# Mamba scan, mixture of experts, latent attention and feed-forward layers, fp32

A Trainium2 kernel in Tile, and a series of changes to it. Each change is traced through the code, then its result is given.

The kernel runs four batches through a state-space stage, an eight-expert stage with a feed-forward layer, a causal attention stage and a last feed-forward layer. In the first stage `scan(b)` loops over 16 states and advances the generator `front(b + 1)` between them, so that the next batch is prepared while VectorE scans and TensorE sums the states into `yp`. In the attention stage `maxima` finds each query's causal maximum, `exps` forms the weights for key blocks in PSUM and SBUF, and `weigh` multiplies them by the values into `po`, with one extra column per head for the denominator. Tiles come from pools whose tags share a fixed number of slots, and the semaphores between engines are generated from the reads and writes of those tiles. Each stage opens its own pools, while `const`, `keep` and `small` stay open throughout.

## The inputs

The reference program's inputs, by name, type and shape:

~~~text
L0_attn_a_hidden_states: float32 [4, 512, 128]
L0_attn_a_rms1_w: float32 [128]
L0_attn_a_rms2_w: float32 [128]
L0_attn_a_in_proj_w: float32 [128, 512]
L0_attn_a_conv_w: float32 [256, 1, 4]
L0_attn_a_conv_b: float32 [256]
L0_attn_a_x_proj_w: float32 [256, 96]
L0_attn_a_dt_proj_w: float32 [64, 256]
L0_attn_a_dt_proj_b: float32 [256]
L0_attn_a_A_log: float32 [256, 16]
L0_attn_a_D_skip: float32 [256]
L0_attn_a_out_proj_w: float32 [256, 128]
L0_attn_a_router_w: float32 [128, 8]
L0_attn_a_Wg: float32 [8, 128, 512]
L0_attn_a_Wu: float32 [8, 128, 512]
L0_attn_a_Wd: float32 [8, 512, 128]
L0_attn_b_W_dq: float32 [64, 128]
L0_attn_b_W_uq: float32 [128, 64]
L0_attn_b_W_dkv: float32 [64, 128]
L0_attn_b_W_uk: float32 [128, 64]
L0_attn_b_W_uv: float32 [128, 64]
L0_attn_b_W_o: float32 [128, 128]
L0_ffn_w_gate: int32 [384, 128]
L0_ffn_w_up: int32 [384, 128]
L0_ffn_w_down: int32 [128, 384]
~~~

## The kernel

This version passes the check below.

~~~python
from contextlib import ExitStack
import concourse.bass as bass
import concourse.tile as tile
from concourse import mybir
from concourse.masks import make_identity
from concourse._compat import with_exitstack
F32 = mybir.dt.float32
I32 = mybir.dt.int32
AF = mybir.ActivationFunctionType
ALU = mybir.AluOpType
AX = mybir.AxisListType
PSUM = bass.MemoryType.PSUM
P = 128
B, L, C = 4, 512, 128
NT = L // P
EI, NS, KW, DTR = 256, 16, 4, 64
NE = EI // P
NEXP, FF = 8, 512
NFC = FF // P
HID = 384
NHC = HID // P
NH, HS, KVL = 16, 8, 64
NG = 4
EPS = 1e-5
BIG = 3.0e38
@with_exitstack
def block_kernel(ctx, tc, x, rms1_w, rms2_w, in_proj_w, conv_w, conv_b, x_proj_w,
                 dt_proj_w, dt_proj_b, A_log, D_skip, out_proj_w, router_w, Wg, Wu, Wd,
                 W_dq, W_dqT, W_uqT, W_dkvT, W_uk, W_uv, W_oT, w_gateT, w_upT, w_downT, out):
    nc = tc.nc
    const = ctx.enter_context(tc.tile_pool(name="const", bufs=1))
    keep = ctx.enter_context(tc.tile_pool(name="keep", bufs=B))
    small = ctx.enter_context(tc.tile_pool(name="small", bufs=4))
    xs = []
    for b in range(B):
        xt = keep.tile([P, NT, C], F32, tag="x", name=f"x{b}")
        nc.sync.dma_start(xt, x[b].rearrange("(t p) c -> p t c", p=P))
        xs.append(xt)
    def load(name, shape, src, eng=None, dt=F32):
        t = const.tile(shape, dt, tag=name, name=name)
        (eng or nc.sync).dma_start(t, src)
        return t
    def column(v, n):
        return v.rearrange("(c p o) -> p c o", p=P, o=1)
    r1w = load("r1w", [P, 1, 1], column(rms1_w, 1), nc.scalar)
    w_in = load("w_in", [P, 2 * EI], in_proj_w, nc.scalar)
    cw = load("cw", [P, NE, KW], conv_w.rearrange("(c p) o k -> p c (o k)", p=P), nc.scalar)
    cb = load("cb", [P, NE, 1], column(conv_b, NE), nc.scalar)
    w_xp = load("w_xp", [P, NE, DTR + 2 * NS], x_proj_w.rearrange("(c p) m -> p c m", p=P), nc.scalar)
    w_dt = load("w_dt", [DTR, EI], dt_proj_w, nc.scalar)
    dtb = load("dtb", [P, NE, 1], column(dt_proj_b, NE), nc.scalar)
    A = load("A", [P, NE, NS], A_log.rearrange("(c p) n -> p c n", p=P), nc.scalar)
    Dk = load("Dk", [P, NE, 1], column(D_skip, NE), nc.scalar)
    w_op = load("w_op", [P, NE, C], out_proj_w.rearrange("(c p) m -> p c m", p=P))
    r2w = load("r2w", [P, 1, 1], column(rms2_w, 1))
    w_rt = load("w_rt", [P, NEXP], router_w)
    wg_m = load("wg_m", [P, NEXP, FF], Wg.rearrange("e p f -> p e f"))
    wu_m = load("wu_m", [P, NEXP, FF], Wu.rearrange("e p f -> p e f"))
    wd_m = load("wd_m", [P, NEXP, NFC, C], Wd.rearrange("e (c p) m -> p e c m", p=P))
    ig = load("ig", [P, HID], w_gateT, dt=I32)
    iu = load("iu", [P, HID], w_upT, dt=I32)
    idn = load("idn", [P, NHC, C], w_downT.rearrange("(c p) m -> p c m", p=P), dt=I32)
    w_qk = const.tile([P, 2 * KVL], F32, tag="w_qk", name="w_qk")
    nc.sync.dma_start(w_qk[:, 0:KVL], W_dqT)
    nc.sync.dma_start(w_qk[:, KVL : 2 * KVL], W_dkvT)
    w_dq = load("w_dq", [KVL, C], W_dq)
    w_uq = load("w_uq", [KVL, C], W_uqT)
    w_uk = load("w_uk", [P, KVL], W_uk)
    w_uv = load("w_uv", [P, KVL], W_uv)
    w_o = load("w_o", [P, C], W_oT)
    ident = const.tile([P, P], F32, tag="ident", name="ident")
    make_identity(nc, ident)
    cmask = const.tile([P, L], F32, tag="cmask", name="cmask")
    nc.gpsimd.memset(cmask, 0.0)
    nc.gpsimd.affine_select(
        out=cmask[:, L - P : L], in_=cmask[:, L - P : L], pattern=[[-1, P]],
        compare_op=ALU.is_ge, fill=-BIG, base=0, channel_multiplier=1,
    )
    cmaskT = const.tile([P, P], F32, tag="cmaskT", name="cmaskT")
    nc.gpsimd.memset(cmaskT, 0.0)
    nc.gpsimd.affine_select(
        out=cmaskT, in_=cmaskT, pattern=[[1, P]],
        compare_op=ALU.is_ge, fill=-BIG, base=0, channel_multiplier=-1,
    )
    rank_i = const.tile([P, NEXP], I32, tag="rank_i", name="rank_i")
    nc.gpsimd.iota(rank_i, pattern=[[-1, NEXP]], base=NEXP, channel_multiplier=0)
    rank = const.tile([P, NEXP], F32, tag="rank", name="rank")
    nc.vector.tensor_copy(rank, rank_i)
    minus = const.tile([P, 1], F32, tag="minus", name="minus")
    nc.vector.tensor_reduce(
        minus, ident.rearrange("p (j r) -> p j r", r=32)[:, :, HS], AX.X, ALU.add, negate=True
    )
    def rsqrt(v, n):
        r = small.tile([P, n], F32, tag=f"rs{n}", name="rs_r")
        t = small.tile([P, n], F32, tag=f"rt{n}", name="rs_t")
        nc.vector.tensor_scalar(
            t.bitcast(I32), v.bitcast(I32), 1, None, ALU.logical_shift_right
        )
        nc.vector.tensor_scalar(
            r.bitcast(I32), t.bitcast(I32), -1.0, float(0x5F3759DF), ALU.mult, ALU.add
        )
        for _ in range(4):
            nc.vector.tensor_tensor(t, r, r, ALU.mult)
            nc.vector.scalar_tensor_tensor(t, t, -0.5, v, ALU.mult, ALU.mult)
            nc.vector.scalar_tensor_tensor(r, t, 1.5, r, ALU.add, ALU.mult)
        return r
    def moments(src, n=NT):
        mv = small.tile([P, NT, 2], F32, tag="mv", name="mv")
        st = small.tile([P, NT, 6], F32, tag="st", name="st")
        for t in range(NT):
            nc.vector.bn_stats(st[:, t, :], src[:, t, :])
        for t in range(NT):
            nc.vector.bn_aggr(mv[:, t, :], st[:, t, :])
        return mv
    def layernorm(dst, src):
        mv = moments(src)
        v = small.tile([P, NT], F32, tag="v", name="ln_v")
        nc.vector.tensor_scalar(v, mv[:, :, 1], EPS, None, ALU.add)
        r = rsqrt(v, NT)
        for t in range(NT):
            nc.vector.tensor_scalar(
                dst[:, t, :], src[:, t, :], mv[:, t, 0:1], r[:, t : t + 1], ALU.subtract, ALU.mult
            )
    def rmsnorm(dst, src):
        mv = moments(src)
        v = small.tile([P, NT], F32, tag="v", name="rms_v")
        nc.vector.tensor_tensor(v, mv[:, :, 0], mv[:, :, 0], ALU.mult)
        nc.vector.scalar_tensor_tensor(v, v, EPS, mv[:, :, 1], ALU.add, ALU.add)
        r = rsqrt(v, NT)
        for t in range(NT):
            nc.vector.tensor_scalar(dst[:, t, :], src[:, t, :], r[:, t : t + 1], None, ALU.mult)
    def transposed(ps, dst, src, scale=None):
        pt = ps.tile([P, L], F32, tag="mm", name="pt")
        for t in range(NT):
            nc.tensor.transpose(pt[:, t * P : (t + 1) * P], src[:, t, :], ident)
        if scale is None:
            nc.scalar.copy(dst, pt)
        else:
            nc.scalar.activation(dst, pt, AF.Copy, scale=scale)
    hsT = [keep.tile([P, L], F32, tag="hsT", name=f"hsT{b}") for b in range(B)]
    base = [keep.tile([P, NT, C], F32, tag="base", name=f"base{b}") for b in range(B)]
    gates = [keep.tile([P, NT, NEXP], F32, tag="gates", name=f"gates{b}") for b in range(B)]
    nc.scalar.activation(A, A, AF.Exp)
    nc.vector.tensor_scalar(A, A, -1.0, None, ALU.mult)
    with ExitStack() as first:
        w1 = first.enter_context(tc.tile_pool(name="s1", bufs=1))
        w2 = first.enter_context(tc.tile_pool(name="s2", bufs=2))
        w3 = first.enter_context(tc.tile_pool(name="s3", bufs=3))
        ps_b = first.enter_context(tc.tile_pool(name="ps_b", bufs=2, space=PSUM))
        ps_y = first.enter_context(tc.tile_pool(name="ps_y", bufs=1, space=PSUM))
        ps = first.enter_context(tc.tile_pool(name="ps_m", bufs=2, space=PSUM))
        h0, xi, sz, dbc, delta, du = {}, {}, {}, {}, {}, {}
        def front(b):
            h0[b] = h = w2.tile([P, NT, C], F32, tag="h0", name=f"h0_{b}")
            layernorm(h, xs[b])
            hn = w1.tile([P, NT, C], F32, tag="hn", name="hn")
            rmsnorm(hn, h)
            hT = w1.tile([P, L], F32, tag="hT", name="hT")
            transposed(ps, hT, hn, r1w[:, 0, :])
            xp = w1.tile([P, NE, L + KW - 1], F32, tag="xp", name="xp")
            nc.gpsimd.memset(xp[:, :, 0 : KW - 1], 0.0)
            sz[b] = w2.tile([P, NE, L], F32, tag="sz", name=f"sz_{b}")
            for m in range(2 * NE):
                pm = ps.tile([P, L], F32, tag="mm", name="pm")
                nc.tensor.matmul(pm, w_in[:, m * P : (m + 1) * P], hT, start=True, stop=True)
                nc.scalar.copy(xp[:, m, KW - 1 :] if m < NE else sz[b][:, m - NE, :], pm)
            yield
            xi[b] = w2.tile([P, NE, L], F32, tag="xi", name=f"xi_{b}")
            for e in range(NE):
                xc = xi[b][:, e, :]
                nc.vector.tensor_scalar(xc, xp[:, e, 0:L], cw[:, e, 0:1], None, ALU.mult)
                for k in range(1, KW):
                    nc.vector.scalar_tensor_tensor(
                        xc, xp[:, e, k : k + L], cw[:, e, k : k + 1], xc, ALU.mult, ALU.add
                    )
            yield
            for e in range(NE):
                xc = xi[b][:, e, :]
                nc.scalar.activation(xc, xc, AF.Silu, bias=cb[:, e, :])
            nc.scalar.activation(sz[b], sz[b], AF.Silu)
            pm = ps.tile([P, L], F32, tag="mm", name="pdbc")
            for e in range(NE):
                nc.tensor.matmul(
                    pm[: DTR + 2 * NS, :], w_xp[:, e, :], xi[b][:, e, :],
                    start=(e == 0), stop=(e == NE - 1),
                )
            dbc[b] = w2.tile([DTR + 2 * NS, L], F32, tag="dbc", name=f"dbc_{b}")
            nc.scalar.copy(dbc[b], pm[: DTR + 2 * NS, :])
            yield
            y = w1.tile([P, NE, L], F32, tag="sp_y", name="sp_y")
            r = w1.tile([P, NE, L], F32, tag="sp_r", name="sp_r")
            d = w1.tile([P, NE, L], F32, tag="sp_d", name="sp_d")
            delta[b] = dl = w2.tile([P, NE, L], F32, tag="delta", name=f"delta_{b}")
            for e in range(NE):
                pd = ps.tile([P, L], F32, tag="mm", name="pd")
                nc.tensor.matmul(
                    pd, w_dt[:, e * P : (e + 1) * P], dbc[b][0:DTR, :], start=True, stop=True
                )
                nc.scalar.activation(y[:, e, :], pd, AF.Abs, bias=dtb[:, e, :])
                nc.scalar.activation(r[:, e, :], pd, AF.Relu, bias=dtb[:, e, :])
            nc.scalar.activation(y, y, AF.Exp, scale=-1.0)
            nc.scalar.activation(dl, y, AF.Ln, bias=1.0)
            nc.vector.tensor_scalar(d, y, 1.0, -1.0, ALU.add, ALU.add)
            nc.gpsimd.tensor_tensor(d, y, d, ALU.subtract)
            nc.vector.tensor_tensor(dl, dl, d, ALU.add)
            nc.vector.tensor_tensor(dl, dl, r, ALU.add)
            du[b] = w2.tile([P, NE, L], F32, tag="du", name=f"du_{b}")
            nc.gpsimd.tensor_tensor(du[b], dl, xi[b], ALU.mult)
        def scan(b, ahead):
            yp = ps_y.tile([P, NE, L], F32, tag="yp", name="yp")
            def accumulate(n, hc):
                for e in range(NE):
                    nc.tensor.matmul(
                        yp[:, e, :], ident, hc[:, e, :], start=(n == 0), stop=(n == NS - 1)
                    )
            late = []
            for n in range(NS):
                pb = ps_b.tile([P, L], F32, tag="pb", name="pb")
                pc = ps_b.tile([P, L], F32, tag="pc", name="pc")
                for i, pp in ((n, pb), (NS + n, pc)):
                    nc.tensor.matmul(
                        pp,
                        ident[DTR : DTR + 2 * NS, DTR + i : DTR + i + 1].to_broadcast([2 * NS, P]),
                        dbc[b][DTR : DTR + 2 * NS, :], start=True, stop=True,
                    )
                da = w3.tile([P, NE, L], F32, tag="da", name="da")
                for e in range(NE):
                    nc.scalar.activation(da[:, e, :], delta[b][:, e, :], AF.Exp, scale=A[:, e, n : n + 1])
                cs = w3.tile([P, L], F32, tag="cs", name="cs", bufs=2)
                nc.scalar.copy(cs, pc)
                bx = w3.tile([P, NE, L], F32, tag="bx", name="bx", bufs=2)
                nc.vector.tensor_tensor(
                    bx, du[b], pb.unsqueeze(1).to_broadcast([P, NE, L]), ALU.mult
                )
                hst = w3.tile([P, NE, L], F32, tag="hst", name="hst", bufs=2)
                for e in range(NE):
                    nc.vector.tensor_tensor_scan(
                        hst[:, e, :], da[:, e, :], bx[:, e, :], 0.0, ALU.mult, ALU.add
                    )
                hc = w3.tile([P, NE, L], F32, tag="hc", name="hc")
                nc.gpsimd.tensor_tensor(
                    hc, hst, cs.unsqueeze(1).to_broadcast([P, NE, L]), ALU.mult
                )
                if n % 3 == 1:
                    next(ahead, None)
                late.append((n, hc))
                if len(late) > 1:
                    accumulate(*late.pop(0))
            accumulate(*late.pop(0))
            return yp
        def close(b, yp):
            y = w1.tile([P, NE, L], F32, tag="sp_y", name="y")
            for e in range(NE):
                nc.vector.scalar_tensor_tensor(
                    y[:, e, :], xi[b][:, e, :], Dk[:, e, :], yp[:, e, :], ALU.mult, ALU.add
                )
            nc.gpsimd.tensor_tensor(y, y, sz[b], ALU.mult)
            po = ps.tile([P, NT, C], F32, tag="mm", name="po")
            for t in range(NT):
                for e in range(NE):
                    nc.tensor.matmul(
                        po[:, t, :], y[:, e, t * P : (t + 1) * P], w_op[:, e, :],
                        start=(e == 0), stop=(e == NE - 1),
                    )
            h2 = w2.tile([P, NT, C], F32, tag="h2", name="h2")
            nc.vector.tensor_tensor(h2, h0[b], po, ALU.add)
            nc.gpsimd.tensor_tensor(base[b], xs[b], h2, ALU.add)
            hs = w1.tile([P, NT, C], F32, tag="hs", name="hs")
            rmsnorm(hs, h2)
            transposed(ps, hsT[b], hs, r2w[:, 0, :])
            route(b)
        def route(b):
            pl = ps.tile([P, NT, NEXP], F32, tag="mm", name="pl")
            for t in range(NT):
                nc.tensor.matmul(
                    pl[:, t, :], hsT[b][:, t * P : (t + 1) * P], w_rt, start=True, stop=True
                )
            def tmp(name, n=NEXP):
                return small.tile([P, NT, n], F32, tag=name, name=name)
            def wide(a):
                return a.to_broadcast([P, NT, NEXP])
            lg = tmp("lg")
            nc.vector.tensor_copy(lg, pl)
            best = tmp("best", 1)
            ez = tmp("ez")
            key = tmp("key")
            first = tmp("first", 1)
            sel = tmp("sel")
            hot = tmp("hot")
            ranks = rank.unsqueeze(1).to_broadcast([P, NT, NEXP])
            nc.vector.tensor_reduce(best[:, :, 0], lg, AX.X, ALU.max)
            nc.vector.tensor_tensor(ez, lg, wide(best), ALU.subtract)
            nc.scalar.activation(ez, ez, AF.Exp)
            for k, hit in enumerate((sel, hot)):
                if k:
                    nc.vector.tensor_reduce(best[:, :, 0], lg, AX.X, ALU.max)
                nc.vector.tensor_tensor(key, lg, wide(best), ALU.is_equal)
                nc.vector.tensor_tensor(key, key, ranks, ALU.mult)
                nc.vector.tensor_reduce(first[:, :, 0], key, AX.X, ALU.max)
                nc.vector.tensor_tensor(hit, key, wide(first), ALU.is_equal)
                if not k:
                    nc.vector.scalar_tensor_tensor(lg, hit, -BIG, lg, ALU.mult, ALU.add)
            nc.vector.tensor_tensor(sel, sel, hot, ALU.add)
            tot = tmp("tot", 1)
            nc.vector.tensor_reduce(tot[:, :, 0], ez, AX.X, ALU.add)
            nc.vector.reciprocal(tot, tot)
            nc.vector.tensor_tensor(ez, ez, sel, ALU.mult)
            nc.vector.tensor_tensor(gates[b], ez, wide(tot), ALU.mult)
        for _ in front(0):
            pass
        for b in range(B):
            close(b, scan(b, front(b + 1) if b + 1 < B else iter(())))
    fwg = const.tile([P, HID], F32, tag="fwg", name="fwg")
    fwu = const.tile([P, HID], F32, tag="fwu", name="fwu")
    fwd = const.tile([P, NHC, C], F32, tag="fwd", name="fwd")
    for to, of in ((fwg, ig), (fwu, iu), (fwd, idn)):
        nc.vector.tensor_scalar(to, of, 1.0 / 127.0, None, ALU.mult)
    def ffn(work, ps_g, ps_d, src, dst, b):
        xn = work.tile([P, NT, C], F32, tag="xn", name="xn")
        layernorm(xn, src)
        xT = work.tile([P, L], F32, tag="xT", name="xT")
        transposed(ps_d, xT, xn)
        yield
        hT = work.tile([P, NHC, L], F32, tag="fh", name="fh")
        for f in range(NHC):
            glu(work, ps_g, hT[:, f, :], fwg[:, f * P : (f + 1) * P], fwu[:, f * P : (f + 1) * P], xT)
        yield
        pd = ps_d.tile([P, NT, C], F32, tag="mm", name="fpd")
        for t in range(NT):
            for f in range(NHC):
                nc.tensor.matmul(
                    pd[:, t, :], hT[:, f, t * P : (t + 1) * P], fwd[:, f, :],
                    start=(f == 0), stop=(f == NHC - 1),
                )
        nc.vector.tensor_tensor(dst, src, pd, ALU.add)
    def glu(work, ps_g, dst, wg, wu, xT):
        pg = ps_g.tile([P, L], F32, tag="pg", name="pg")
        pu = ps_g.tile([P, L], F32, tag="pu", name="pu")
        nc.tensor.matmul(pg, wg, xT, start=True, stop=True)
        nc.tensor.matmul(pu, wu, xT, start=True, stop=True)
        sg = work.tile([P, L], F32, tag="sg", name="sg", bufs=3)
        nc.scalar.activation(sg, pg, AF.Silu)
        nc.vector.tensor_tensor(dst, sg, pu, ALU.mult)
    with ExitStack() as third:
        w2 = third.enter_context(tc.tile_pool(name="m2", bufs=2))
        ps_g = third.enter_context(tc.tile_pool(name="ps_g", bufs=2, space=PSUM))
        ps_d = third.enter_context(tc.tile_pool(name="ps_d", bufs=2, space=PSUM))
        def down(b, e, hT):
            pd = ps_d.tile([P, NT, C], F32, tag="mm", name="mpd")
            for t in range(NT):
                for f in range(NFC):
                    nc.tensor.matmul(
                        pd[:, t, :], hT[:, f, t * P : (t + 1) * P], wd_m[:, e, f, :],
                        start=(f == 0), stop=(f == NFC - 1),
                    )
            ye = w2.tile([P, NT, C], F32, tag="ye", name="ye")
            nc.vector.tensor_tensor(
                ye, gates[b][:, :, e : e + 1].to_broadcast([P, NT, C]), pd, ALU.mult
            )
            nc.gpsimd.tensor_tensor(base[b], base[b], ye, ALU.add)
        late = []
        feed = None
        for b in range(B):
            for e in range(NEXP):
                hT = w2.tile([P, NFC, L], F32, tag="mh", name="mh")
                for f in range(NFC):
                    cols = slice(f * P, (f + 1) * P)
                    glu(w2, ps_g, hT[:, f, :], wg_m[:, e, cols], wu_m[:, e, cols], hsT[b])
                late.append((b, e, hT))
                if len(late) > 1:
                    down(*late.pop(0))
                if b and e in (1, 2, 3):
                    if e == 1:
                        feed = ffn(w2, ps_g, ps_d, base[b - 1], xs[b - 1], b - 1)
                    next(feed, None)
        down(*late.pop(0))
        for _ in ffn(w2, ps_g, ps_d, base[B - 1], xs[B - 1], B - 1):
            pass
    with ExitStack() as fourth:
        w1 = fourth.enter_context(tc.tile_pool(name="a1", bufs=1))
        w2 = fourth.enter_context(tc.tile_pool(name="a2", bufs=2))
        w3 = fourth.enter_context(tc.tile_pool(name="a3", bufs=3))
        ps = fourth.enter_context(tc.tile_pool(name="ps_s", bufs=3, space=PSUM))
        ps_t = fourth.enter_context(tc.tile_pool(name="ps_t", bufs=3, space=PSUM))
        ps_o = fourth.enter_context(tc.tile_pool(name="ps_o", bufs=1, space=PSUM))
        pad = w1.tile([P, NH, 32], F32, tag="pad", name="pad")
        nc.gpsimd.memset(pad, 0.0)
        nc.vector.tensor_copy(pad[0:KVL, :, 0:HS], w_uq.rearrange("p (h d) -> p h d", d=HS))
        pk = ps.tile([P, L], F32, tag="mm", name="pk")
        nc.tensor.matmul(pk[:, 0:C], w_uq, w_dq, start=True, stop=True)
        m1 = w1.tile([P, C], F32, tag="m1", name="m1")
        nc.vector.tensor_copy(m1, pk[:, 0:C])
        pk = ps.tile([P, L], F32, tag="mm", name="pk")
        nc.tensor.matmul(pk[KVL:P, 0:C], w_uk, m1, start=True, stop=True)
        nc.vector.tensor_copy(
            pad[KVL:P, :, 0:HS], pk[KVL:P, 0:C].rearrange("p (h d) -> p h d", d=HS)
        )
        pk = ps.tile([P, L], F32, tag="mm", name="pk")
        nc.tensor.matmul(pk[KVL:P, 0:C], w_uv, w_o, start=True, stop=True)
        veff = w1.tile([P, C], F32, tag="veff", name="veff")
        nc.vector.tensor_copy(veff[KVL:P, :], pk[KVL:P, 0:C])
        tops = []
        vs = []
        for i in range(2):
            mx = w1.tile([P, NT, NH, 32], F32, tag=f"mx{i}", name=f"mx{i}")
            nc.gpsimd.memset(mx, 0.0)
            tops.append(mx)
            va = w1.tile([P, NT, NH, HS + 1], F32, tag=f"va{i}", name=f"va{i}")
            nc.gpsimd.memset(va, 1.0)
            vs.append(va)
        def project(b):
            xn = w2.tile([P, NT, C], F32, tag="axn", name="axn")
            layernorm(xn, xs[b])
            xT = w2.tile([P, L], F32, tag="axT", name="axT")
            transposed(ps, xT, xn)
            pq = ps.tile([P, L], F32, tag="mm", name="pq")
            nc.tensor.matmul(pq, w_qk, xT, start=True, stop=True)
            qk = w2.tile([P, L], F32, tag="qk", name="qk")
            nc.scalar.copy(qk, pq)
            qT = w2.tile([P, NG, L], F32, tag="qT", name="qT")
            kT = w2.tile([P, NG, L], F32, tag="kT", name="kT")
            for g in range(NG):
                wide = pad[:, 4 * g : 4 * g + 4, :].rearrange("p h r -> p (h r)")
                pq = ps.tile([P, L], F32, tag="mm", name="pq")
                nc.tensor.matmul(pq, wide[0:KVL, :], qk[0:KVL, :], start=True, stop=True)
                nc.scalar.copy(qT[:, g, :], pq)
                pq = ps.tile([P, L], F32, tag="mm", name="pq")
                nc.tensor.matmul(pq, wide[KVL:P, :], qk[KVL:P, :], start=True, stop=True)
                nc.vector.tensor_scalar(kT[:, g, :], pq, minus, None, ALU.add)
            va = vs[b % 2]
            pv = ps.tile([P, NT, C], F32, tag="mm", name="pv")
            for t in range(NT):
                nc.tensor.matmul(
                    pv[:, t, :], qk[KVL:P, t * P : (t + 1) * P], veff[KVL:P, :], start=True, stop=True
                )
            for t in range(NT):
                nc.vector.tensor_copy(
                    va[:, t, :, 0:HS], pv[:, t, :].rearrange("p (h d) -> p h d", d=HS)
                )
            return qT, kT, va
        def maxima(b, qT, kT):
            mx = tops[b % 2]
            for g in range(NG):
                for t in range(NT):
                    w = (t + 1) * P
                    for j in range(4):
                        rows = slice(32 * j, 32 * j + 32)
                        sc = ps.tile([P, L], F32, tag="mm", name="sc")
                        nc.tensor.matmul(
                            sc[:, 0:w], qT[rows, g, t * P : w], kT[rows, g, 0:w], start=True, stop=True
                        )
                        junk = w2.tile([P, L], F32, tag="junk", name="junk")
                        nc.vector.tensor_tensor_reduce(
                            junk[:, 0:w], sc[:, 0:w], cmask[:, L - w : L], 1.0, -BIG,
                            ALU.add, ALU.max, mx[:, t, 4 * g + j, HS : HS + 1],
                        )
                pm = ps.tile([P, L], F32, tag="mm", name="pmx")
                for t in range(NT):
                    nc.tensor.transpose(
                        pm[:, t * P : (t + 1) * P],
                        mx[:, t, 4 * g : 4 * g + 4, :].rearrange("p h r -> p (h r)"), ident,
                    )
                nc.vector.tensor_tensor(qT[:, g, :], qT[:, g, :], pm, ALU.add)
        scale = float(HS) ** -0.5
        def attend(b, qT, kT, va):
            po = ps_o.tile([P, 2, 512], F32, tag="po", name="po")
            acc = po[:, :, 0 : 2 * NH * (HS + 1)].rearrange(
                "p a (t h d) -> p a t h d", t=2, d=HS + 1
            )
            def exps(name, blocks):
                pt = ps_t.tile([P, L], F32, tag="st", name="st")
                for h, k, c in blocks:
                    rows = slice(32 * (h % 4), 32 * (h % 4) + 32)
                    n = L - k * P
                    nc.tensor.matmul(
                        pt[:, c : c + n], kT[rows, h // 4, k * P : (k + 1) * P],
                        qT[rows, h // 4, k * P : L], start=True, stop=True,
                    )
                n = len(blocks)
                step = blocks[-1][2] // P or 1
                diag = pt.rearrange("p (a c) -> p a c", c=P)[:, 0 : step * (n - 1) + 1 : step, :]
                nc.vector.tensor_tensor(
                    diag, diag, cmaskT.unsqueeze(1).to_broadcast([P, n, P]), ALU.add
                )
                p = w3.tile([P, L], F32, tag=name, name=name)
                nc.scalar.activation(p, pt, AF.Exp, scale=scale)
                return p
            def weigh(h, p0, p13, p2, c2):
                where = ((p0, 0), (p13, 0), (p2, c2), (p13, L - P))
                for t in range(NT):
                    for k in range(t + 1):
                        p, c = where[k]
                        c += (t - k) * P
                        nc.tensor.matmul(
                            acc[:, t // 2, t % 2, h, :], p[:, c : c + P], va[:, k, h, :],
                            start=(k == 0), stop=(k == t),
                        )
            late = []
            for h in (0, 1, 2, 3, 8, 9, 10, 11):
                pair = [
                    (exps("p0", [(i, 0, 0)]), exps("p13", [(i, 1, 0), (i, 3, L - P)]))
                    for i in (h, h + 4)
                ]
                p2 = exps("p2", [(h, 2, 0), (h + 4, 2, 2 * P)])
                while late:
                    weigh(*late.pop(0))
                for i in range(2):
                    late.append((h + 4 * i, *pair[i], p2, 2 * P * i))
            while late:
                weigh(*late.pop(0))
            rec = w2.tile([P, NT, NH], F32, tag="rec", name="rec")
            yn = w2.tile([P, NT, NH, HS], F32, tag="yn", name="yn")
            for a in range(2):
                ts2 = slice(2 * a, 2 * a + 2)
                nc.vector.reciprocal(rec[:, ts2, :], acc[:, a, :, :, HS])
                for i in range(2):
                    t = 2 * a + i
                    nc.vector.tensor_tensor(
                        yn[:, t], rec[:, t, :].unsqueeze(2).to_broadcast([P, NH, HS]),
                        acc[:, a, i, :, 0:HS], ALU.mult,
                    )
            nc.gpsimd.tensor_tensor(
                base[b], xs[b], yn.rearrange("p t h d -> p t (h d)"), ALU.add
            )
        def scores(b):
            qT, kT, va = project(b)
            maxima(b, qT, kT)
            return qT, kT, va
        ready = scores(0)
        for b in range(B):
            cur = ready
            if b + 1 < B:
                ready = scores(b + 1)
            attend(b, *cur)
    with ExitStack() as fifth:
        w2 = fifth.enter_context(tc.tile_pool(name="f2", bufs=2))
        ps_g = fifth.enter_context(tc.tile_pool(name="ps_g2", bufs=2, space=PSUM))
        ps_d = fifth.enter_context(tc.tile_pool(name="ps_d2", bufs=2, space=PSUM))
        steps = []
        for b in range(B):
            o = w2.tile([P, NT, C], F32, tag="o", name="o")
            f = ffn(w2, ps_g, ps_d, base[b], o, b)
            next(f)
            next(f)
            steps.append((b, f, o))
            while len(steps) > (1 if b + 1 < B else 0):
                i, g, res = steps.pop(0)
                next(g, None)
                nc.sync.dma_start(out[i].rearrange("(t p) c -> p t c", p=P), res)
_A = "L0_attn_a_"
_B = "L0_attn_b_"
_F = "L0_ffn_"
_INS = [
    ("x", _A + "hidden_states", False),
    ("rms1_w", _A + "rms1_w", False),
    ("rms2_w", _A + "rms2_w", False),
    ("in_proj_w", _A + "in_proj_w", False),
    ("conv_w", _A + "conv_w", False),
    ("conv_b", _A + "conv_b", False),
    ("x_proj_w", _A + "x_proj_w", False),
    ("dt_proj_w", _A + "dt_proj_w", False),
    ("dt_proj_b", _A + "dt_proj_b", False),
    ("A_log", _A + "A_log", False),
    ("D_skip", _A + "D_skip", False),
    ("out_proj_w", _A + "out_proj_w", False),
    ("router_w", _A + "router_w", False),
    ("Wg", _A + "Wg", False),
    ("Wu", _A + "Wu", False),
    ("Wd", _A + "Wd", False),
    ("W_dq", _B + "W_dq", False),
    ("W_dqT", _B + "W_dq", True),
    ("W_uqT", _B + "W_uq", True),
    ("W_dkvT", _B + "W_dkv", True),
    ("W_uk", _B + "W_uk", False),
    ("W_uv", _B + "W_uv", False),
    ("W_oT", _B + "W_o", True),
    ("w_gateT", _F + "w_gate", True),
    ("w_upT", _F + "w_up", True),
    ("w_downT", _F + "w_down", True),
]
def kernel(**inputs):
    import numpy as _np
    import concourse.bacc as _bacc
    import concourse.tile as _tile
    from concourse import mybir as _mybir
    from concourse.bass_utils import run_bass_kernel_spmd as _run
    nc = _bacc.Bacc("TRN2", target_bir_lowering=False, num_devices=1)
    arrays, args = {}, []
    for name, of, flip in _INS:
        a = _np.asarray(inputs[of])
        a = _np.ascontiguousarray(a.T if flip else a)
        arrays[f"in_{name}_dram"] = a
        args.append(nc.dram_tensor(f"in_{name}_dram", a.shape, _mybir.dt.from_np(a.dtype), kind="ExternalInput").ap())
    args.append(nc.dram_tensor("out_0_dram", (B, L, C), F32, kind="ExternalOutput").ap())
    with _tile.TileContext(nc) as tc:
        block_kernel(tc, *args)
    r = _run(nc, [arrays], core_ids=[0])
    return r.results[0]["out_0_dram"]
~~~

## The check

Each version is built for the chip and then run in the instruction-level simulator with its race detector on. The run must end, and the outputs must be finite and agree with the reference within bounds. A version can fail by a data race (a PSUM bank conflict among them), a semaphore race, a deadlock, NaN or inf, wrong values, a read of memory that it has not written, or a refusal by the build. The simulator fills memory that was never written with NaN and refuses most reads of bytes that still belong to an earlier tile. Tile gives a tile its slot at its first write; tiles of one tag take their slots in the order in which the code first writes them, while other ready work may be reordered; a deadlock over slots is found when the kernel is built.

## Change 1, to the kernel above

~~~diff
--- before.py
+++ after.py
@@ -75,12 +75,6 @@
     nc.gpsimd.affine_select(
         out=cmask[:, L - P : L], in_=cmask[:, L - P : L], pattern=[[-1, P]],
         compare_op=ALU.is_ge, fill=-BIG, base=0, channel_multiplier=1,
-    )
-    cmaskT = const.tile([P, P], F32, tag="cmaskT", name="cmaskT")
-    nc.gpsimd.memset(cmaskT, 0.0)
-    nc.gpsimd.affine_select(
-        out=cmaskT, in_=cmaskT, pattern=[[1, P]],
-        compare_op=ALU.is_ge, fill=-BIG, base=0, channel_multiplier=-1,
     )
     rank_i = const.tile([P, NEXP], I32, tag="rank_i", name="rank_i")
     nc.gpsimd.iota(rank_i, pattern=[[-1, NEXP]], base=NEXP, channel_multiplier=0)
@@ -241,7 +235,7 @@
                 nc.gpsimd.tensor_tensor(
                     hc, hst, cs.unsqueeze(1).to_broadcast([P, NE, L]), ALU.mult
                 )
-                if n % 3 == 1:
+                if n % 4 == 2:
                     next(ahead, None)
                 late.append((n, hc))
                 if len(late) > 1:
@@ -265,7 +259,7 @@
             h2 = w2.tile([P, NT, C], F32, tag="h2", name="h2")
             nc.vector.tensor_tensor(h2, h0[b], po, ALU.add)
             nc.gpsimd.tensor_tensor(base[b], xs[b], h2, ALU.add)
-            hs = w1.tile([P, NT, C], F32, tag="hs", name="hs")
+            hs = w2.tile([P, NT, C], F32, tag="hs", name="hs")
             rmsnorm(hs, h2)
             transposed(ps, hsT[b], hs, r2w[:, 0, :])
             route(b)
@@ -476,14 +470,13 @@
                         pt[:, c : c + n], kT[rows, h // 4, k * P : (k + 1) * P],
                         qT[rows, h // 4, k * P : L], start=True, stop=True,
                     )
-                n = len(blocks)
-                step = blocks[-1][2] // P or 1
-                diag = pt.rearrange("p (a c) -> p a c", c=P)[:, 0 : step * (n - 1) + 1 : step, :]
-                nc.vector.tensor_tensor(
-                    diag, diag, cmaskT.unsqueeze(1).to_broadcast([P, n, P]), ALU.add
-                )
                 p = w3.tile([P, L], F32, tag=name, name=name)
                 nc.scalar.activation(p, pt, AF.Exp, scale=scale)
+                for h, k, c in blocks:
+                    nc.gpsimd.affine_select(
+                        out=p[:, c : c + P], in_=p[:, c : c + P], pattern=[[1, P]],
+                        compare_op=ALU.is_ge, fill=0.0, base=0, channel_multiplier=-1,
+                    )
                 return p
             def weigh(h, p0, p13, p2, c2):
                 where = ((p0, 0), (p13, 0), (p2, c2), (p13, L - P))
~~~

The causal mask in `exps` moves from a `cmaskT` add before the Exp to a zero-fill `affine_select` on `p` after it, `front` is advanced at `n % 4 == 2`, and `hs` moves to `w2`. Two things are to be checked: whether `front(b + 1)` runs to its end within `scan(b)`, and whether `p` holds finite, causally masked weights when `weigh` reads it.

`front` has three `yield` lines, so four `next` calls carry it to its end. Over n = 0 to 15, `n % 4 == 2` holds at 2, 6, 10 and 14. The fourth call runs the segment that writes `delta[b]` and `du[b]`, so all that `scan(b + 1)` reads is issued within `scan(b)`.

`exps` fills all 512 columns of `pt`: 512 for `p0`, 384 + 128 for `p13`, 256 + 256 for `p2`. Partitions are keys, columns are queries, and each diagonal block starts at `c`. `affine_select` keeps column − partition >= 0 and replaces the rest by 0.0, so no Exp of a future key survives. Kept scores had their causal maximum subtracted through `minus`, so their Exp is finite. `p` lies in SBUF, which GpSimd can access, and the dependencies through it order Exp, select and the matmuls of `weigh`.

The second `hs` slot adds 2,048 B and the absent `cmaskT` returns 512 B. The six open SBUF pools need 212,448 of about 212,992 B per partition.

Verdict: it passes the check.

Result: the version passed the check.

## Change 2, on top of change 1

~~~diff
--- before.py
+++ after.py
@@ -235,7 +235,7 @@
                 nc.gpsimd.tensor_tensor(
                     hc, hst, cs.unsqueeze(1).to_broadcast([P, NE, L]), ALU.mult
                 )
-                if n % 4 == 2:
+                if n % 3 == 1:
                     next(ahead, None)
                 late.append((n, hc))
                 if len(late) > 1:
@@ -243,7 +243,7 @@
             accumulate(*late.pop(0))
             return yp
         def close(b, yp):
-            y = w1.tile([P, NE, L], F32, tag="sp_y", name="y")
+            y = w1.tile([P, NE, L], F32, tag="y", name="y")
             for e in range(NE):
                 nc.vector.scalar_tensor_tensor(
                     y[:, e, :], xi[b][:, e, :], Dk[:, e, :], yp[:, e, :], ALU.mult, ALU.add
~~~

The tile `y` in `close` gets its own tag `y` in `w1` instead of sharing `sp_y` with `front`, and `front` is advanced at `n % 3 == 1`. Two things are to be checked: whether the pools open in the first stage fit in SBUF with the added slot, and whether `front(b + 1)` completes within `scan(b)` at the new steps.

Scheduling happens when `_tile.TileContext` is left, and `const` stays open throughout, so its later tiles `fwg`, `fwu` and `fwd` count too. Per partition `const` takes 67.2 KiB, `keep` 24.5 and `small` 3.75. `s1` holds `hn`, `hT`, `xp`, `sp_y`, `sp_r`, `sp_d` and now `y`: 2 + 2 + 4.03 + 4 × 4 = 24.03 KiB. `s2` holds two slots each of `h0`, `dbc`, `h2`, `hs`, `sz`, `xi`, `delta` and `du`: 2 × 24 = 48 KiB. Together that is 167.5 KiB.

The Trainium skill's page "SBUF — State Buffer" gives 224 − 16 = 208 KiB per partition, which leaves about 40.5 KiB for `s3`. That pool needs 12 for `da`, 12 for `hc`, 8 for `bx`, 8 for `hst` and 4 for `cs`, which is 44 KiB. It does not fit, so the kernel cannot be built.

`front` has four segments, and `n % 3 == 1` holds at 1, 4, 7, 10 and 13. It ends at n = 10 and the fifth call returns None. That place holds, but the program never runs.

Verdict: the build refuses it.

Result: the version was refused by the build.

~~~text
ValueError: Not enough space for pool "s3" with 44 kb per partition, max_allocated=0 in MemoryType.SB. There was 40.375 kb per partition left
  Pool allocated at kernel.py:142
  line 589, in kernel: block_kernel(tc, *args)
~~~

## Change 3, on top of change 1

~~~diff
--- before.py
+++ after.py
@@ -235,7 +235,7 @@
                 nc.gpsimd.tensor_tensor(
                     hc, hst, cs.unsqueeze(1).to_broadcast([P, NE, L]), ALU.mult
                 )
-                if n % 4 == 2:
+                if n % 3 == 1:
                     next(ahead, None)
                 late.append((n, hc))
                 if len(late) > 1:
@@ -461,7 +461,7 @@
             acc = po[:, :, 0 : 2 * NH * (HS + 1)].rearrange(
                 "p a (t h d) -> p a t h d", t=2, d=HS + 1
             )
-            def exps(name, blocks):
+            def exps(name, width, blocks):
                 pt = ps_t.tile([P, L], F32, tag="st", name="st")
                 for h, k, c in blocks:
                     rows = slice(32 * (h % 4), 32 * (h % 4) + 32)
@@ -489,16 +489,16 @@
                             start=(k == 0), stop=(k == t),
                         )
             late = []
-            for h in (0, 1, 2, 3, 8, 9, 10, 11):
+            for h in range(0, NH, 2):
                 pair = [
-                    (exps("p0", [(i, 0, 0)]), exps("p13", [(i, 1, 0), (i, 3, L - P)]))
-                    for i in (h, h + 4)
+                    (exps("p0", L, [(i, 0, 0)]), exps("p13", L, [(i, 1, 0), (i, 3, L - P)]))
+                    for i in (h, h + 1)
                 ]
-                p2 = exps("p2", [(h, 2, 0), (h + 4, 2, 2 * P)])
+                p2 = exps("p2", L, [(h, 2, 0), (h + 1, 2, 2 * P)])
                 while late:
                     weigh(*late.pop(0))
                 for i in range(2):
-                    late.append((h + 4 * i, *pair[i], p2, 2 * P * i))
+                    late.append((h + i, *pair[i], p2, 2 * P * i))
             while late:
                 weigh(*late.pop(0))
             rec = w2.tile([P, NT, NH], F32, tag="rec", name="rec")
~~~

Heads in `attend` are paired as `h` and `h + 1` instead of `h` and `h + 4`, `exps` takes an unused `width`, and `front` is advanced at `n % 3 == 1`. Two things are to be checked: whether the two matmuls that fill the `p2` scores may write one `pt` bank from their row groups, and whether `weigh` receives each head's own tiles exactly once.

`pt` is `[P, L]` in F32, 2 KiB per partition, which is one PSUM bank. For `p2` at h = 4, head 4 multiplies `rows` 0 to 31 into columns 0 to 255, and head 5 multiplies `rows` 32 to 63 into columns 256 to 511. Both outputs span 128 partitions, hence all four quadrants. The Exp that reads `pt` comes after the loop, so no wait separates the two, only issue order on TensorE.

The Trainium skill's page "TensorE: Matmul & The Clock Gate" states that K = 32 matmuls on distinct row groups run concurrently. Its page "PSUM — Partial Sum Buffer" forbids different row tiles one bank and quadrant at a time and leaves the ordering to software. Heads h and h + 4 share `h % 4`; h and h + 1 never do. The two writes of one `st` bank race, on the chip as well.

`weigh` receives heads 0 to 15 once each, with `pair[i]` and `p2` column 0 or 256 of head h + i. `width` is never read, and five advances cover the four segments of `front`.

Verdict: it fails with a data race.

Result: the version failed with a data race.

~~~text
PsumBankConflict: PSUM bank conflict (core 0): PE WRITE(st_4942) and the earlier PE WRITE(st_4942) both use PSUM bank 5, partitions 0-31, and nothing orders them: the earlier instruction is PE instruction #1464 and engine PE is only synchronized with PE instructions through #1459. PSUM collision: two Tensor Engine matmuls from different row tiles (stationary operands at SBUF partitions 0 and 32, tiling mode 32x128) write the same PSUM bank quadrant (partitions 0-127 and 0-127) without ordering. The PE array runs different row tiles of one tiling mode concurrently; on trn2 this is NRT error 1004 (PSUM_COLLISION) at 4 or more fp32 columns per matmul and silently wrong sums at 1-2 columns. Order the two with a semaphore wait, or put them on different banks. (neuron-cc's scheduler fences such pairs, in a pass concourse does not run; Tile serializes the accesses to each PSUM bank.)
[cut]
~~~

## Change 4, on top of change 1

~~~diff
--- before.py
+++ after.py
@@ -235,7 +235,7 @@
                 nc.gpsimd.tensor_tensor(
                     hc, hst, cs.unsqueeze(1).to_broadcast([P, NE, L]), ALU.mult
                 )
-                if n % 4 == 2:
+                if n % 3 == 1:
                     next(ahead, None)
                 late.append((n, hc))
                 if len(late) > 1:
@@ -498,7 +498,7 @@
                 while late:
                     weigh(*late.pop(0))
                 for i in range(2):
-                    late.append((h + 4 * i, *pair[i], p2, 2 * P * i))
+                    late.append((h + i, *pair[i], p2, 2 * P * i))
             while late:
                 weigh(*late.pop(0))
             rec = w2.tile([P, NT, NH], F32, tag="rec", name="rec")
~~~

The head number stored in `late` becomes `h + i` instead of `h + 4 * i`, and `front` is advanced at `n % 3 == 1`. Two things are to be checked: whether the head number in each `late` entry is the head whose scores fill its `p0`, `p13` and `p2` columns, and whether `weigh` writes all sixteen heads of `acc` before `reciprocal` reads it.

`pair` is built for `i in (h, h + 4)`, and `p2` holds head h at column 0 and head h + 4 at column 256. The second entry is `h + 1` with `pair[1]` and column 256, so the weights of head h + 4 carry the number h + 1.

h takes 0 to 3 and 8 to 11, so the stored numbers are 0 to 4 and 8 to 12. Heads 5, 6, 7, 13, 14 and 15 never reach `weigh`, the only writer of `acc`. Each head has 9 columns; `reciprocal` reads `acc[:, a, :, :, HS]` for all sixteen, for head 5 at t = 0 column 53. `ps_o` follows 3 + 3 banks and so covers the last two, where `ps_m` stood after 4 + 2; the expert stage uses only six. The last two tiles of `ps_m` are `pt` of `transposed` and `pl` of `route`; the bytes that `reciprocal` reads first still belong to that `pt`, and the read is refused. A chip would read stale values.

Heads 4 and 12 also end with the weights of heads 7 and 15. Those wrong values would show only when outputs are compared, after this read. The five advances do complete `front`.

Verdict: it reads memory that it has not written, or goes out of bounds.

Result: the version read memory that it had not written, or went out of bounds.

~~~text
RuntimeError: Attempt to read data for psum tensor po_4835 (id: 658) accessed memory that's potentially conflicting with
  - pt_2143 (line 127, id: 175)
~~~
